# Rotary softplus attention layer followed by top-two mixture-of-experts feed-forward

A Trainium2 kernel in raw Bass, and a series of changes to it. Each change is traced through the code, then its result is given.

The kernel runs `attention` and then `experts`, each as one block with a separate program per engine; explicit semaphores order the engines within a block. Attention walks 256 steps over 16 head groups: PE writes scores into three two-bank `spsum` tensors, ACT takes exponentials into `prob`, PE accumulates values in `opsum`, and Pool or DVE normalises into `onorm`. Side jobs for projections, norms and routing share PSUM banks through the PE and DVE counters `s_full` and `s_free`. Finished rows sit in the double-buffered `ress`, from which Pool scatters each token to two slots of `disp_d`, counted by `s_scat`. The expert phase loads 640 rows per expert, multiplies them in high and low parts, adds the bias on DVE, and scatter-adds the results into `sum_d` before a final normalisation.

## The inputs

The reference program's inputs, by name, type and shape:

~~~text
L0_attn_x: float32 [4, 1024, 256]
L0_attn_wq: float32 [256, 256]
L0_attn_wk: float32 [256, 256]
L0_attn_wv: float32 [256, 256]
L0_attn_wo: float32 [256, 256]
L0_attn_pope_bias: float32 [16, 16]
L0_ffn_router_w: float32 [256, 8]
L0_ffn_router_b: float32 [8]
L0_ffn_w1: float32 [8, 256, 1024]
L0_ffn_b1: float32 [8, 1024]
L0_ffn_w2: float32 [8, 1024, 256]
L0_ffn_b2: float32 [8, 256]
~~~

## The kernel

This version passes the check below. Parts that the changes do not touch are left out, as marked.

~~~python
from contextlib import ExitStack
import concourse.bass as bass
from concourse import mybir
F32 = mybir.dt.float32
F32R = mybir.dt.float32r
BF16 = mybir.dt.bfloat16
I32 = mybir.dt.int32
ALU = mybir.AluOpType
ACT = mybir.ActivationFunctionType
AX = mybir.AxisListType
P = 128
BATCH, SEQ, DIM, HEADS = 4, 1024, 256, 16
HD = DIM // HEADS
EXPERTS, HIDDEN = 8, 1024
TOKENS = BATCH * SEQ
CAP = -(-TOKENS * 5 // (EXPERTS * 4))
SLOTS = EXPERTS * CAP
EPS = 1e-5
PI = 3.1415927410125732
KC = DIM // P
TB = SEQ // P
GH = 4
GROUPS = HEADS // GH
HALF = SEQ // 2
STEPS = 2 * TB
NG = BATCH * GROUPS
NSTEP = NG * STEPS
ROWS = 2 * HD
TERMS = ((0, 0), (0, 1), (1, 0))
BOUND = 60.0
ST = CAP // P
HK = HIDDEN // P
CH = CAP // 2
GATES = DIM
TOKEN = DIM + EXPERTS
WIDE = TOKEN + 1
OOB = 2 * SLOTS
def misc_schedule():
    at = {}
    def put(s, job):
        at.setdefault(s, []).append(job)
    for i in range(4):
# ... lines 43 to 76 left out
def softplus_steps(at):
    big = sorted(s for s in at if any(job[0] in ("qk", "v", "project") for job in at[s]))
    steps = {}
    for s in at:
        for job in at[s]:
            if job[0] == "qk":
                later = [h for h in big if s + 2 <= h <= s + TB]
                steps[4 * job[1] + job[2]] = later[0] if later and s >= 0 else s + 1
    steps[7] = 17
    return steps
UNITS = [(b, 0, TB) for b in range(BATCH - 1)] + [(BATCH - 1, 0, TB // 2), (BATCH - 1, TB // 2, TB)]
ORDER = [(blk // 2, blk % 2) for blk in range(2 * NG - 4)] + [(NG - 2, 0), (NG - 1, 0), (NG - 2, 1), (NG - 1, 1)]
LOOP = dict(project=(10, 12, 16, 18), rstd=20, norm=21, pairs=(22, 25, 27, 30), turn=(24, 26, 28, 31),
            router=(25, 27, 29, 32), exp=33, top=35, place=40)
TAIL = [LOOP] * (BATCH - 1) + [
    dict(project=(-10, -9, -7, -6), rstd=-4, norm=-4, pairs=(-4, -3), exp=-3, top=-3, place=0),
    dict(place=1)]
def build(nc, x_d, xT_d, wq_d, wk_d, wv_d, wo_d, bias_d, wr_d, br_d, w1_d, b1_d, w2_d, b2_d,
          trig_d, ident_d, tri_d, blocks_d, rev_d, base_d, blank_d, number_d, wop_d, woz_d, tile_d, out):
    jobs = misc_schedule()
    soft_at = softplus_steps(jobs)
    first, last = min(jobs), NSTEP + TAIL[-1]["place"] + 1
    number, n = {}, 0
    for s in range(first, last + 1):
        for job in jobs.get(s, ()):
            number[job] = n
            n += 1
    split_d = nc.dram_tensor("split_scratch", (2, BATCH, 2, HEADS, 2 * HD, SEQ), F32).ap()
    disp_d = nc.dram_tensor("dispatched", (SLOTS, WIDE), F32).ap()
    sum_d = nc.dram_tensor("sum_scratch", (TOKENS + CAP, DIM), F32).ap()
    with ExitStack() as both:
        sb2 = lambda name, shape, dt=F32: both.enter_context(nc.sbuf_tensor(name, shape, dt))
        ident = sb2("ident", [P, P])
        area_k = sb2("area_k", [P, KC * 2 * SEQ])
        area_q = sb2("area_q", [P, 2, 2, SEQ], F32R)
        area_s = sb2("area_s", [P, 2 * 2 * 2 * HALF], F32R)
        areas = (area_k, area_q, area_s)
        attention(nc, jobs, soft_at, number, first, last, x_d, xT_d, wq_d, wk_d, wv_d, wo_d, bias_d, wr_d,
                  br_d, trig_d, ident_d, tri_d, blocks_d, rev_d, base_d, blank_d, number_d, wop_d, woz_d, w1_d,
                  w2_d, split_d, disp_d, sum_d, ident, areas)
        experts(nc, w1_d, b1_d, w2_d, b2_d, tile_d, disp_d, sum_d, ident, areas, out)
# ... lines 118 to 124 left out
def attention(nc, jobs, soft_at, number, first, last, x_d, xT_d, wq_d, wk_d, wv_d, wo_d, bias_d, wr_d, br_d,
              trig_d, ident_d, tri_d, blocks_d, rev_d, base_d, blank_d, number_d, wop_d, woz_d, w1_d, w2_d,
              split_d, disp_d, sum_d, ident, areas):
    with ExitStack() as ctx:
        sb = lambda name, shape, dt=F32: ctx.enter_context(nc.sbuf_tensor(name, shape, dt))
        sem = lambda name: ctx.enter_context(nc.semaphore(name))
# ... lines 131 to 164 left out
        NPB, NSB = 4, 3
# ... lines 166 to 184 left out
        spsum = [ctx.enter_context(nc.psum_tensor(f"spsum{i}", [P, 2, HALF], F32)) for i in range(NSB)]
        opsum = ctx.enter_context(nc.psum_tensor("opsum", [P, HALF], F32))
        misc = ctx.enter_context(nc.psum_tensor("misc", [P, HALF], F32))
# ... lines 188 to 211 left out
        GEN = 2 * GH * TB
        NCONST = 9
# ... lines 214 to 216 left out
        banks = [misc, *(b[:, 0, :] for b in spsum)]
        def bank(job):
            n = number[job]
            if n < early:
                return banks[n % len(banks)]
            return banks[(n - late) % len(banks)] if n >= late else misc
        def last_bank(t):
            n = t - TB // 2
            return spsum[(2, 0)[n // 2]][:, n % 2, :]
        def jobs_at(s):
            return jobs.get(s, ())
        def softplus_at(s):
            return [u for u in sorted(soft_at) if soft_at[u] == s]
        def splits_at(s):
            return softplus_at(s - 1)
        def sums_at(s, part):
            if s in (NSTEP - 2 * TB + 1 + part, NSTEP - TB + 1 + part):
                return s // TB - 1
            s -= (2, 5)[part]
            return s // TB - 1 if TB <= s < NSTEP - 2 * TB and s % TB == 0 else None
# ... lines 237 to 239 left out
        def pairs_at(s):
            return [(u, i) for u, (b, t0, t1) in enumerate(UNITS) for i in range((t1 - t0) // 2)
                    if "pairs" in TAIL[u] and s == STEPS * GROUPS * (b + 1) + TAIL[u]["pairs"][i]]
        def tail_at(s, what):
            for u, (b, _, _) in enumerate(UNITS):
                if s == STEPS * GROUPS * (b + 1) + TAIL[u].get(what, TB * NSTEP):
                    return u
            return None
# ... lines 248 to 255 left out
        def stored(eng, c, i):
            if c:
                eng.wait_ge(s_store[i], 32 * c)
            else:
                eng.wait_ge(s_first[i], 32)
        def store(eng, c, i):
# ... lines 262 to 265 left out
            for part in range(2):
                eng.dma_start(split_d[qk, b, part, 8 * ct:8 * ct + 8, :, HALF * half:HALF * (half + 1)]
                              .rearrange("h (d t) n -> (h d) t n", t=2),
                              split[u % 2][:, part].bitcast(F32)
                              ).then_inc(s_store[i] if c else s_first[i], 16)
        def write_x1(eng, u, done):
            b, t0, t1 = UNITS[u]
            eng.wait_ge(s_x1, rows_ready[u + 1])
            eng.dma_start(sum_d[b * SEQ + P * t0:b * SEQ + P * t1].rearrange("(t p) d -> p t d", p=P),
                          ress[b % 2][:, t0:t1, 0:DIM]).then_inc(done, 16)
        @block.sync
        def _(sp):
            sp.dma_start(ang[:, 0, :], bias_d).then_inc(s_bias, 16)
            sp.dma_start(wqkv[:, 0], wq_d).then_inc(s_wqk, 16)
            sp.dma_start(xT, xT_d[0]).then_inc(s_xT, 16)
# ... lines 281 to 286 left out
            sp.dma_start(br[:], br_d.to_broadcast((P, EXPERTS))).then_inc(s_const, 16)
            sp.dma_start(ident[:], ident_d).then_inc(s_const, 16)
            sp.dma_start(tri_f[:], tri_d).then_inc(s_const, 16)
            sp.dma_start(blocks_f[:], blocks_d).then_inc(s_const, 16)
            sp.dma_start(rev[:].rearrange("p t e -> p (t e)"), rev_d).then_inc(s_const, 16)
            sp.dma_start(token_no[:], number_d).then_inc(s_const, 16)
            sp.dma_start(slot_base[:].rearrange("p t e -> p (t e)"), base_d).then_inc(s_const, 16)
            sp.dma_start(ress[0][:, :, 0:DIM], x_d[0]).then_inc(s_res, 16)
            def fill_half(n):
                for i in (2 * n, 2 * n + 1):
                    stored(sp, 0, i)
                cols = slice(HALF * n, HALF * (n + 1))
                for qk in range(2):
                    for part in range(2):
                        sp.dma_start(stacks[0][:, qk, part, cols].bitcast(F32),
                                     split_d[qk, 0, part, 0:GH, :, cols].rearrange("h r n -> (h r) n")
                                     ).then_inc(s_fill[0] if n else s_half, 16)
            def fill(grp):
                b, h0, par = grp // GROUPS, GH * (grp % GROUPS), grp % 2
                for i in range(4):
                    stored(sp, grp // 2, i)
                if grp >= 2:
                    sp.wait_ge(s_score, 2 * STEPS * (grp - 1))
                for qk in range(2):
                    for part in range(2):
# ... lines 312 to 315 left out
            def fill_crossed():
                grp, par = NG - 1, (NG - 1) % 2
                b, h0 = grp // GROUPS, GH * (grp % GROUPS)
                for i in range(4):
                    stored(sp, grp // 2, i)
                sp.wait_ge(s_score, 2 * STEPS * (grp - 1))
                for n in range(2):
                    cols = slice(HALF * n, HALF * (n + 1))
# ... lines 324 to 339 left out
            def gather_heads(blk):
# ... lines 341 to 343 left out
                if b >= 2 and blk % (2 * GROUPS) == 0:
                    sp.wait_ge(s_full, number["project", b - 2, 3] + 1)
                for j in range(GH):
                    r = (g % 2) * GH * HD + HD * j
# ... lines 348 to 355 left out
            for grp in range(NG):
# ... lines 357 to 369 left out
                if grp % GROUPS == 1 and b:
                    if b >= 2:
                        sp.wait_ge(s_scat, 16 * 2 * TB * (b - 1))
                        sp.wait_ge(s_x1d, 16 * (b - 1))
                    sp.dma_start(ress[b % 2][:, :, 0:DIM], x_d[b]).then_inc(s_res, 16)
                if grp == NG - 1:
                    sp.wait_ge(s_hi, NG * 2)
# ... lines 377 to 379 left out
            for u in range(len(UNITS)):
                if UNITS[u][0] == BATCH - 1:
                    write_x1(sp, u, s_x1l)
            sp.wait_ge(s_x1l, 16 * (len(UNITS) - BATCH + 1))
        @block.gpsimd
        def _(pool):
            pool.memset(row_ones[:].bitcast(F32), 1.0).then_inc(s_krow, 1)
            def clear_slots():
                pool.wait_ge(s_blank, 16)
                pool.dma_start(disp_d.rearrange("(t p) d -> p t d", p=P),
                               blank[:].unsqueeze(1).to_broadcast((P, SLOTS // P, WIDE))
# ... lines 391 to 394 left out
            def split_rest(c, i):
                u = 4 * c + i
                raw = raws[u % 2]
                pool.wait_ge(s_raw, u + 1)
                if c:
                    pool.wait_ge(s_full, number["norms", c - 1] + 1)
                if c:
                    pool.tensor_tensor(square[:, i], raw[:], raw[:], ALU.mult).then_inc(s_square, 1)
                pool.wait_ge(s_hi, u + 1)
                pool.tensor_tensor(split[u % 2][:, 1], embs[u % 2][:], split[u % 2][:, 0].bitcast(F32),
                                   ALU.subtract).then_inc(s_split, 1)
                if c:
                    store(pool, c, i)
            def save(u):
                if UNITS[u][0] < BATCH - 1:
                    write_x1(pool, u, s_x1d)
                pool.wait_ge(s_x1, rows_ready[u + 1])
                pool.wait_ge(s_idx, 2 * u + (2 if UNITS[u][0] < BATCH - 1 else 1))
                pool.wait_ge(s_zero, 32)
            def scatter_rows(u, t, k):
                pool.indirect_dma_start(
                    disp_d, bass.IndirectOffsetOnAxis(ap=scatter_idx[:, k, t:t + 1], axis=0),
                    ress[UNITS[u][0] % 2][:, t, :], None, bounds_check=SLOTS - 1,
                    oob_is_err=False).then_inc(s_scat, 16)
            def scatters_at(u, t):
                b, t0, t1 = UNITS[u]
                if b == BATCH - 1:
                    return ()
                pace = 4 if b < BATCH - 2 else 3
                return [n for n in range(2 * t0, 2 * t1) if t == 2 + pace * n // 2]
            def scatter(u, tiles):
                for k in range(2):
                    if k:
                        pool.wait_ge(s_idx, 2 * u + 2)
                    for t in tiles:
                        scatter_rows(u, t, k)
            def normalise(blk):
                if blk:
                    pool.wait_ge(s_aT, 16 * GH * blk)
                pool.wait_ge(s_sums, 2 * blk + 2)
                pool.tensor_tensor(onorm[:], oraw[:], oden[:], ALU.mult).then_inc(s_norm, 1)
            for s in range(first, last + 1):
                for u in splits_at(s):
                    split_rest(u // 4, u % 4)
                if s == 12:
                    clear_slots()
                if (blk := sums_at(s, 1)) is not None:
                    normalise(blk)
                for u, (b, t0, t1) in enumerate(UNITS):
                    t = s - (STEPS * GROUPS * (b + 1) + TAIL[u]["place"])
                    if t == 0:
                        save(u)
                    if b == BATCH - 1 and t == 0:
                        scatter(u, range(t0, t1))
                    for n in scatters_at(u, t):
                        pool.wait_ge(s_score, 2 * s)
                        scatter_rows(u, n // 2, n % 2)
            pool.wait_ge(s_scat, 16 * 2 * TB * BATCH)
            pool.wait_ge(s_x1d, 16 * (BATCH - 1))
        @block.scalar
        def _(act):
            done = [0]
            def chained(ins):
                done[0] += 1
                ins.then_inc(s_actchain, 1)
                act.wait_ge(s_actchain, done[0])
# ... lines 461 to 474 left out
            def first_square(u):
                act.wait_ge(s_raw, u + 1)
                act.activation(square[:, u], raws[u % 2][:], ACT.Square).then_inc(s_square, 1)
            def rstd_guess(u):
                _, t0, t1 = UNITS[u]
                act.wait_ge(s_var, u + 1)
                chained(act.activation(lnt[:, 1, t0:t1], lnt[:, 0, t0:t1], ACT.Ln))
                act.activation(lnt[:, 2, t0:t1], lnt[:, 1, t0:t1], ACT.Exp, scale=-0.5).then_inc(s_rstd, 1)
            def weight_halves():
# ... lines 484 to 486 left out
                act.copy(w1s[:, 0], raw1).then_inc(s_whi, 1)
                act.wait_ge(s_score, 2 * (NSTEP - TB))
                act.copy(w2s[:, 0], raw2).then_inc(s_whi, 1)
            def gates_exp(u):
                _, t0, t1 = UNITS[u]
                act.wait_ge(s_logit, u + 1)
                act.activation(rt[:, 0, t0:t1], rt[:, 1, t0:t1], ACT.Exp).then_inc(s_gexp, 1)
            for s in range(first, last + 1):
                if 0 <= s < NSTEP:
                    for u in (2 * s, 2 * s + 1):
                        act.wait_ge(s_score, u + 1)
                        if u >= NPB:
                            act.wait_ge(s_pv, (u - NPB) // 2 + 1)
# ... lines 500 to 521 left out
        def _(pe):
            def begin(job):
                n = number[job]
                if n >= late:
                    pe.wait_ge(s_free, max(n - len(banks) + 1, late))
                elif n >= early:
                    pe.wait_ge(s_free, n)
                elif n >= len(banks):
                    pe.wait_ge(s_free, n - len(banks) + 1)
            def run(job):
                kind, c, i = (*job, 0)[:3]
                misc = bank(job)
# ... lines 534 to 568 left out
                elif kind == "means":
                    pe.wait_ge(s_const, 16 * NCONST)
                    pe.wait_ge(s_krow, 1)
                    for k in range(KC):
                        ins = pe.matmul(misc[:, 0:EXPERTS], row_ones[:].bitcast(F32), wr[:, k, :],
# ... lines 574 to 595 left out
                elif kind == "router":
                    pe.wait_ge(s_free, number["turn", c, i] + 1)
                    for t in range(2):
                        for k in range(KC):
# ... lines 600 to 647 left out
            def aside(grp):
                with nc.body(f"shifted{grp}", parent=branched[grp], valid_engines=[pe.engine]):
                    group(grp, True)
                    pe.br(f"joined{grp}")
            def row_maxima(grp, s0):
                par = grp % 2
                pe.wait_ge(s_free, sum(len(jobs_at(i)) for i in range(first, s0)))
                filled(pe, grp)
                base = (GEN + 2) * grp
# ... lines 657 to 668 left out
                pe.wait_ge(g_free, base + GEN + 1)
                pe.transpose(misc[0:GH * TB, 0:P], gneg[:], ident[:]).then_inc(g_full, 1)
                pe.wait_ge(g_row, 16 * GH * (grp + 1))
                pe.wait_ge(s_krow, 1)
            def scores(s, shifted):
                (grp, qh), kt = ORDER[s // TB], s % TB
                par = grp % 2
                cols = slice(HALF * qh, HALF * (qh + 1))
                for i, (a, b) in enumerate(TERMS):
                    for j in range(GH):
# ... lines 679 to 684 left out
                        if i == 2 and not shifted and j % 2 == 1:
                            ins.then_inc(s_score, 1)
                if shifted:
                    for j in range(GH):
# ... lines 689 to 691 left out
                        if j % 2 == 1:
                            ins.then_inc(s_score, 1)
            def values(s):
                (grp, _), kt = ORDER[s // TB], s % TB
                b, h0 = grp // GROUPS, GH * (grp % GROUPS)
                if s % (STEPS * GROUPS) == 0:
                    pe.wait_ge(s_free, number["v", b, 3] + 1)
                pe.wait_ge(s_exp, 2 * s + 2)
                if kt == 0 and s >= TB:
                    pe.wait_ge(s_ofree, s // TB)
                for j in range(GH):
                    ins = pe.matmul(opsum[32 * j:32 * j + HD + 1, :], val[b % 2][:, kt, h0 + j, :],
                                    prob[(2 * s + j // 2) % NPB][:, HALF * (j % 2):HALF * (j % 2 + 1)],
                                    start=kt == 0, stop=kt == TB - 1)
                ins.then_inc(s_pv, 1)
            def last_tokens(t):
                tok = slice(P * t, P * (t + 1))
                for k in range(KC):
                    pe.matmul(last_bank(t)[:, 0:TOKEN], xT[:, k, tok], unit[:, k, :], start=k == 0, stop=False)
            def last_heads(t):
                if t > TB // 2:
                    last_tokens(t)
                pe.wait_ge(s_aT, 16 * GH * (2 * NG - 1))
                tok = slice(P * t, P * (t + 1))
                pe.matmul(last_bank(t)[:, 0:TOKEN], aTs[1][:, 0, tok], woT[:, 0, :], start=False, stop=False)
                pe.matmul(last_bank(t)[:, 0:TOKEN], aTs[1][0:P // 2, 1, tok], woT[0:P // 2, 1, :],
                          start=False, stop=False)
            def last_group(t):
                n = t - TB // 2
                pe.wait_ge(s_norm, 2 * NG + n // 2)
                pe.matmul(last_bank(t)[:, 0:TOKEN], onorm[:, P * n:P * (n + 1)], woz[:], start=False, stop=True
                          ).then_inc(s_last, 1)
            for s in range(first, last + 1):
                if s == 0:
                    pe.wait_ge(s_free, early)
                if 0 <= s < NSTEP:
                    if s % STEPS == 0 and s < NSTEP - STEPS:
                        if s:
                            filled(pe, s // STEPS)
                        else:
                            pe.wait_ge(s_half, 64)
                        choose(s // STEPS)
                    continue
                if s == NSTEP:
                    last_tokens(TB // 2)
                    values(s - 1)
                    for job in jobs_at(s):
                        run(job)
                    for t in range(TB // 2, TB - 1):
                        last_heads(t)
                    for t in range(TB // 2, TB - 2):
                        last_group(t)
                    last_heads(TB - 1)
                    for t in range(TB - 2, TB):
                        last_group(t)
                    continue
                for job in jobs_at(s):
                    run(job)
            pe.br("attention_done")
            for grp in range(NG - 1):
                aside(grp)
            nc.switch_bb("attention_done")
        @block.vector
        def _(dve):
            links = [0]
            def link(ins):
                links[0] += 1
                ins.then_inc(s_chain, 1)
                dve.wait_ge(s_chain, links[0])
            counts = {}
            def tell(ins, s):
                counts[s.name] = counts.get(s.name, 0) + 1
                ins.then_inc(s, 1)
                dve.wait_ge(s, counts[s.name])
            link(dve.memset(opsum[:], 0.0))
            dve.wait_ge(s_bias, 16)
            link(dve.tensor_scalar(ang[:, 1, :], ang[:, 0, :], -2 * PI, 0.0, ALU.max, ALU.min))
            link(dve.tensor_scalar(ang[:, 1, :], ang[:, 1, :], PI, None, ALU.add))
# ... lines 770 to 795 left out
            def split_unit(c, i):
                ct, qk, half = c % KC, i % 2, i // 2
                u = 4 * c + i
                raw, soft = raws[u % 2], softs[u % 2]
                dve.wait_ge(s_soft, u + 1)
                if c == 0:
                    if u >= 2:
                        dve.wait_ge(s_square, u - 1)
                    tell(dve.scalar_tensor_tensor(raw[:], bank(("qk", 0, i))[:], 0.0, soft[:], ALU.max, ALU.add),
                         s_raw)
                    dve.sem_inc(s_free, 1)
                    counts[s_free.name] = counts.get(s_free.name, 0) + 1
                else:
                    tell(dve.scalar_tensor_tensor(raw[:], raw[:], 0.0, soft[:], ALU.max, ALU.add), s_raw)
                table, emb = qtrig if qk == 0 else ktrig[:, ct], embs[u % 2]
                if u >= 2:
                    dve.wait_ge(s_split, u - 1)
                link(dve.tensor_tensor(emb[:], raw[:].unsqueeze(1).to_broadcast((P, 2, HALF)),
                                       table[:, :, HALF * half:HALF * (half + 1)], ALU.mult))
                if u >= 2:
                    v = u - 2
                    stored(dve, v // 4, v % 4)
                tell(dve.tensor_copy(split[u % 2][:, 0], emb[:]), s_hi)
            def read_out(job):
                kind, c, i = (*job, 0)[:3]
                if kind == "qk" and c == 0:
                    return
                misc = bank(job)
                dve.wait_ge(s_full, number[job] + 1)
                if kind == "qk":
                    u = 4 * c + i
# ... lines 827 to 866 left out
                elif kind == "tile":
                    b, t0, t1 = UNITS[c]
                    res = ress[b % 2]
                    if i == t0:
                        dve.wait_ge(s_res, 16 * BATCH)
                    link(dve.tensor_copy(rt[:, 2, i], misc[:, DIM:TOKEN]))
                    tell(dve.tensor_tensor(res[:, i, 0:DIM], misc[:, 0:DIM], res[:, i, 0:DIM], ALU.add), s_free)
# ... lines 874 to 892 left out
            def wide(a, n):
                return a.unsqueeze(2).to_broadcast((P, n, EXPERTS))
# ... lines 895 to 902 left out
            def last_outputs():
                blk = 2 * NG - 1
                dve.wait_ge(s_pv, TB * (blk + 1))
                dve.wait_ge(s_norm, blk)
                link(dve.stream_shuffle(oden[:], opsum[:], [HD] * 32))
                dve.wait_ge(s_aT, 16 * GH * blk)
                for half in range(2):
                    cols = slice(HALF // 2 * half, HALF // 2 * (half + 1))
                    link(dve.reciprocal(oden[:, cols], oden[:, cols]))
                    tell(dve.tensor_tensor(onorm[:, cols], opsum[:, cols], oden[:, cols], ALU.mult), s_norm)
            def last_unit():
                u = len(UNITS) - 1
                b, t0, t1 = UNITS[u]
                T = slice(t0, t1)
                link(dve.tensor_copy(ress[b % 2][:, T, TOKEN], token_no[:, TB * b + t0:TB * b + t1]))
                for t in range(t0, t1):
                    dve.wait_ge(s_last, t - t0 + 1)
                    link(dve.bn_stats(stats[:, t, :], last_bank(t)[:, 0:DIM]))
                    link(dve.bn_aggr(mv[:, t, :], stats[:, t, :]))
                    link(dve.tensor_copy(rt[:, 2, t], last_bank(t)[:, DIM:TOKEN]))
                tell(dve.tensor_scalar(lnt[:, 0, T], mv[:, T, 1], EPS, None, ALU.add), s_var)
                dve.wait_ge(s_rstd, u + 1)
                newton(dve, link, lnt[:, :, T])
                tell(dve.scalar_tensor_tensor(rs[:, 7, T], mv[:, T, 0], -1.0, lnt[:, 4, T], ALU.mult, ALU.mult),
                     s_scaled)
                logits(t0, t1)
                top_two(u)
            def norm(u):
                b, t0, t1 = UNITS[u]
                link(dve.tensor_copy(ress[b % 2][:, t0:t1, TOKEN],
# ... lines 933 to 962 left out
            def slots(u, pos):
# ... lines 964 to 973 left out
                if t0 == 0 and b:
                    dve.wait_ge(s_scat, 16 * 2 * TB * b)
                for k in range(2):
                    link(dve.tensor_tensor(rt[:, 10 + k, T], rt[:, 4 + k, T], rt[:, 9, T], ALU.mult))
# ... lines 978 to 984 left out
            def read_outputs(blk):
                dve.wait_ge(s_pv, TB * (blk + 1))
                if blk:
                    dve.wait_ge(s_norm, blk)
                tell(dve.tensor_copy(oraw[:], opsum[:]), s_ofree)
# ... lines 990 to 994 left out
            def general_maxima(grp):
                dve.wait_ge(s_flag, grp // 2 + 1)
                flag = dve.value_load(flags[0:1, grp // 2:grp // 2 + 1], min_val=0, max_val=P)
                with dve.If(flag > 0):
                    full, free = (GEN + 1) * grp, (GEN + 2) * grp
                    for m in range(GEN):
                        dve.wait_ge(g_full, full + m + 1)
                        dve.tensor_reduce(gmax[:, m:m + 1], misc[:], AX.X, ALU.max).then_inc(g_free, 1)
                    dve.wait_ge(g_free, free + GEN)
                    dve.tensor_reduce(gneg[:], gmax[:].rearrange("p (m h) -> p m h", h=2), AX.X, ALU.max,
                                      negate=True).then_inc(g_free, 1)
                    dve.wait_ge(g_full, full + GEN + 1)
                    dve.tensor_copy(grow[:], misc[0:GH * TB, 0:P]).then_inc(g_free, 1)
                    dve.wait_ge(g_free, free + GEN + 2)
                with dve.Else():
                    dve.sem_inc(g_free, GEN + 2)
            for s in range(first, last + 1):
                if 0 < s < NSTEP and s % TB == 0:
                    read_outputs(s // TB - 1)
                if s == NSTEP:
                    last_outputs()
                if 0 <= s < NSTEP - STEPS and s % STEPS == 0:
                    general_maxima(s // STEPS)
                if s == NSTEP - 2 * STEPS:
                    general_maxima(NG - 1)
                for job in jobs_at(s):
                    read_out(job)
                if s == NSTEP:
                    last_unit()
                for u in splits_at(s):
                    split_unit(u // 4, u % 4)
                if s == first + 1:
                    key_angles(0)
                if s == first + 3:
                    set_up()
                if s == 3:
                    key_angles(1)
                for part in range(2):
                    if sums_at(s, part) is not None:
                        sums(part)
                if (u := tail_at(s, "norm")) is not None:
                    norm(u)
                for u, i in pairs_at(s):
                    norm_pair(u, i)
                if (u := tail_at(s, "top")) is not None:
                    top_two(u)
            for n, (raw_w, parts_w) in enumerate(((raw1, w1s), (raw2, w2s))):
                dve.wait_ge(s_whi, n + 1)
                rows = raw_w.shape[1] // 2
                for part in (slice(0, rows), slice(rows, 2 * rows)):
                    dve.tensor_tensor(parts_w[:, 1, part], raw_w[:, part], parts_w[:, 0, part].bitcast(F32),
                                      ALU.subtract)
def newton(dve, link, lnt):
    link(dve.tensor_tensor(lnt[:, 3, :], lnt[:, 2, :], lnt[:, 2, :], ALU.mult))
    link(dve.tensor_tensor(lnt[:, 3, :], lnt[:, 3, :], lnt[:, 0, :], ALU.mult))
    link(dve.tensor_scalar(lnt[:, 3, :], lnt[:, 3, :], -0.5, 1.5, ALU.mult, ALU.add))
    link(dve.tensor_tensor(lnt[:, 4, :], lnt[:, 2, :], lnt[:, 3, :], ALU.mult))
def experts(nc, w1_d, b1_d, w2_d, b2_d, tile_d, disp_d, sum_d, ident, areas, out):
    with ExitStack() as ctx:
        sb = lambda name, shape, dt=F32: ctx.enter_context(nc.sbuf_tensor(name, shape, dt))
        sem = lambda name: ctx.enter_context(nc.semaphore(name))
        raw1, raw2, w1s_0, w2s_0 = weight_views(areas)
# ... lines 1057 to 1068 left out
        NH = 3
# ... lines 1070 to 1082 left out
        CHUNKS = [(0, 0, TB // 2), (0, TB // 2, TB)]
        CHUNKS += [(b, 0, TB) for b in range(1, BATCH - 1)]
        CHUNKS += [(BATCH - 1, 0, TB // 2), (BATCH - 1, TB // 2, TB)]
        def share(n, eighths):
            _, t0, t1 = CHUNKS[n]
            return range(*(t0 + (t1 - t0) * i // 8 for i in eighths))
        POOL_SHARE, ACT_SHARE = (0, 3), (3, 8)
        hp = [ctx.enter_context(nc.psum_tensor(f"hp{i}", [P, 2, HALF], F32)) for i in range(2)]
        yp = [ctx.enter_context(nc.psum_tensor(f"yp{i}", [P, HALF], F32)) for i in range(2)]
        tp = [ctx.enter_context(nc.psum_tensor(f"tp{i}", [P, HALF], F32)) for i in range(2)]
        s_b1, s_bias, s_tile = sem("s_b1"), sem("s_bias2"), sem("s_tile")
        s_w1, s_w1hi, s_w1lo = sem("s_w1"), sem("s_w1hi"), sem("s_w1lo")
        s_w2, s_w2hi, s_w2lo = sem("s_w2"), sem("s_w2hi"), sem("s_w2lo")
        s_rows = [sem(f"s_rows{i}") for i in range(2)]
        s_first = [sem(f"s_first_rows{t}") for t in range(ST)]
        s_turn, s_xhi, s_turned = sem("s_turn"), sem("s_xhi"), sem("s_turned")
        s_h, s_gelu, s_hhi, s_hid = sem("s_h"), sem("s_gelu"), sem("s_hhi"), sem("s_hid")
        s_y, s_biased, s_eo, s_add = sem("s_y"), sem("s_biased"), sem("s_eo"), sem("s_add")
        s_index = sem("s_index")
        s_donep = sem("s_done_pool")
        s_load = [sem(f"s_load{n}") for n in range(len(CHUNKS))]
        s_var, s_rstd = sem("s_var2"), sem("s_rstd2")
        s_shift, s_donea, s_out = sem("s_shift"), sem("s_done_act"), sem("s_out")
        s_chain, s_actchain = sem("s_chain2"), sem("s_actchain2")
        block = ctx.enter_context(nc.Block())
        TURNS = ((0,), (1,), (2,), (3,), (4,))
        @block.sync
        def _(sp):
            def load_rows(e):
                if e >= 2:
                    sp.wait_ge(s_index, e - 1)
                sp.dma_start(rows[e % 2], disp_d[e * CAP:(e + 1) * CAP].rearrange("(t p) d -> p t d", p=P)
                             ).then_inc(s_rows[e % 2], 16)
            def load_weights(e):
                if e >= 2:
                    sp.wait_ge(s_w1lo, KC * (e - 1))
                sp.dma_start(raw1, w1_d[e].rearrange("(k p) n -> p k n", p=P)).then_inc(s_w1, 16)
                if e >= 2:
                    sp.wait_ge(s_w2lo, KC * (e - 1))
                sp.dma_start(raw2, w2_d[e].rearrange("(k p) n -> p k n", p=P)).then_inc(s_w2, 16)
            for t in range(ST):
                sp.dma_start(rows[0][:, t], disp_d[P * t:P * (t + 1)]).then_inc(s_first[t], 16)
            sp.dma_start(b1[:], b1_d).then_inc(s_b1, 16)
            sp.dma_start(tile_no[:], tile_d).then_inc(s_tile, 16)
            load_rows(1)
            load_weights(1)
            sp.dma_start(b2[:].rearrange("p e d -> p (e d)"), b2_d.to_broadcast((P, EXPERTS * DIM))
                         ).then_inc(s_bias, 16)
            for e in range(2, EXPERTS):
                load_rows(e)
                load_weights(e)
            sp.wait_ge(s_add, 16 * ST * EXPERTS)
            for n, (b, t0, t1) in enumerate(CHUNKS):
# ... lines 1136 to 1138 left out
            for n, (b, t0, t1) in enumerate(CHUNKS):
                sp.wait_ge(s_donea, n + 1)
                sp.wait_ge(s_donep, n + 1)
                sp.dma_start(out[b, P * t0:P * t1].rearrange("(p t) d -> p t d", p=P),
                             y[b][:, t0:t1, :]).then_inc(s_out, 16)
            sp.wait_ge(s_out, 16 * len(CHUNKS))
        @block.gpsimd
        def _(pool):
            for e in range(EXPERTS):
                pool.wait_ge(s_index, e + 1)
                if e:
                    pool.wait_ge(s_add, 16 * ST * e)
                for t in range(ST):
                    pool.wait_ge(s_eo, ST * e + t + 1)
                    pool.indirect_dma_start(
                        sum_d, bass.IndirectOffsetOnAxis(ap=add_idx[e % 2][:, t:t + 1], axis=0),
                        eo[e % 2][:, t, :], None, bounds_check=TOKENS + CAP - 1,
                        compute_op=ALU.add).then_inc(s_add, 16)
            for n, (b, _, _) in enumerate(CHUNKS):
                pool.wait_ge(s_shift, n + 1)
                for t in share(n, POOL_SHARE):
                    ins = pool.tensor_scalar(y[b][:, t, :], y[b][:, t, :], lnt[b][:, 4, t:t + 1],
# ... lines 1161 to 1163 left out
        def _(pe):
            def turn(e, t):
                n = ST * e + t
                if e:
                    pe.wait_ge(s_rows[e % 2], 16 * ((e + 1) // 2))
                else:
                    pe.wait_ge(s_first[t], 16)
                if n >= 2:
                    pe.wait_ge(s_turned, n - 1)
                for k in range(KC):
                    ins = pe.transpose(tp[n % 2][:, P * k:P * (k + 1)],
                                       rows[e % 2][:, t, P * k:P * (k + 1)], ident[:])
                ins.then_inc(s_turn, 1)
            for t in range(ST):
                turn(0, t)
            for e in range(EXPERTS):
                if e:
                    pe.wait_ge(s_w1lo, KC * e)
                for m in range(HK):
                    n = HK * e + m
                    if n >= 2:
                        pe.wait_ge(s_gelu, n - 1)
                    for h in range(2):
# ... lines 1187 to 1213 left out
        def _(act):
            def first_half(e):
                act.wait_ge(s_w1, 16 * e)
                if e >= 2:
                    act.wait_ge(s_h, HK * (e - 1))
                act.copy(w1s[e % 2][:, 0], raw1).then_inc(s_w1hi, 1)
# ... lines 1220 to 1224 left out
            act.preload_act_table(ACT.Gelu)
            act.wait_ge(s_b1, 16)
            for e in range(EXPERTS):
                for m in range(HK):
# ... lines 1229 to 1252 left out
            def normalise(n):
                b = CHUNKS[n][0]
                act.wait_ge(s_shift, n + 1)
                for t in share(n, ACT_SHARE):
                    ins = act.activation(y[b][:, t, :], y[b][:, t, :], ACT.Identity,
                                         bias=lnt[b][:, 5, t:t + 1], scale=lnt[b][:, 4, t:t + 1])
                ins.then_inc(s_donea, 1)
# ... lines 1260 to 1265 left out
        def _(dve):
            links = [0]
            def link(ins):
                links[0] += 1
                ins.then_inc(s_chain, 1)
                dve.wait_ge(s_chain, links[0])
            def turned(e, t):
                n = ST * e + t
                if t == 0 and e >= 2:
                    dve.wait_ge(s_h, HK * (e - 1))
                dve.wait_ge(s_turn, n + 1)
                src = tp[n % 2][:, 0:DIM].rearrange("p (k n) -> p k n", k=KC)
                hi, lo = (xe[e % 2][:, i, :, P * t:P * (t + 1)] for i in range(2))
                dve.tensor_copy(hi, src).then_inc(s_xhi, 1)
                dve.wait_ge(s_xhi, n + 1)
                dve.tensor_tensor(lo, src, hi.bitcast(F32), ALU.subtract).then_inc(s_turned, 1)
            def remainder(e, t):
                k = t % KC
                if t < KC:
                    dve.wait_ge(s_w1hi, e)
                    dve.tensor_tensor(w1s[e % 2][:, 1, k], raw1[:, k], w1s[e % 2][:, 0, k].bitcast(F32),
                                      ALU.subtract).then_inc(s_w1lo, 1)
                elif t < 2 * KC:
                    part = slice(HK // KC * k, HK // KC * (k + 1))
                    dve.wait_ge(s_w2hi, e)
                    dve.tensor_tensor(w2s[e % 2][:, 1, part], raw2[:, part],
                                      w2s[e % 2][:, 0, part].bitcast(F32), ALU.subtract
                                      ).then_inc(s_w2lo, 1)
            def index(e):
                if e:
                    dve.wait_ge(s_rows[e % 2], 16 * ((e + 1) // 2))
                else:
                    dve.wait_ge(s_tile, 16)
                    for t in range(ST):
                        dve.wait_ge(s_first[t], 16)
                token = rows[e % 2][:, :, TOKEN]
                if e >= 2:
                    dve.wait_ge(s_add, 16 * ST * (e - 1))
                link(dve.tensor_copy(gate[e % 2][:], rows[e % 2][:, :, GATES + e]))
                link(dve.scalar_tensor_tensor(extra[:], token, float(TOKENS), tile_no[:],
                                              ALU.is_ge, ALU.mult))
                dve.tensor_tensor(add_idx[e % 2][:], extra[:], token, ALU.add).then_inc(s_index, 1)
                dve.wait_ge(s_index, e + 1)
            for t in range(ST):
                turned(0, t)
            for e in range(EXPERTS):
                for m in range(HK):
                    n = HK * e + m
                    dve.wait_ge(s_gelu, n + 1)
                    if m == 0 and e:
                        dve.wait_ge(s_y, ST * e)
                    dve.tensor_copy(hids[:, 0, m], hraw[n % NH][:]).then_inc(s_hhi, 1)
                    dve.wait_ge(s_hhi, n + 1)
                    dve.tensor_tensor(hids[:, 1, m], hraw[n % NH][:], hids[:, 0, m].bitcast(F32),
                                      ALU.subtract).then_inc(s_hid, 1)
                    if m == 1:
                        index(e)
                for t in range(ST):
                    if e + 1 < EXPERTS:
                        for tt in TURNS[t]:
                            turned(e + 1, tt)
                        remainder(e + 1, t)
                    n = ST * e + t
                    dve.wait_ge(s_y, n + 1)
                    if n == 0:
                        dve.wait_ge(s_bias, 16)
                    if n >= 2:
                        dve.wait_ge(s_eo, n - 1)
                    dve.tensor_tensor(biased[n % 2][:], yp[n % 2][:, 0:DIM], b2[:, e, :], ALU.add
                                      ).then_inc(s_biased, 1)
            def variances(n):
                b, t0, t1 = CHUNKS[n]
                dve.wait_ge(s_load[n], 16)
                for t in range(t0, t1):
                    ins = dve.bn_stats(stats[n % 2][:, t, :], y[b][:, t, :])
# ... lines 1341 to 1358 left out
def kernel(L0_attn_x, L0_attn_wq, L0_attn_wk, L0_attn_wv, L0_attn_wo, L0_attn_pope_bias,
# ... lines 1360 to 1363 left out
    def parts(a):
        a = np.asarray(a)
        return np.ascontiguousarray(a.reshape(-1, P, a.shape[1]).transpose(1, 0, 2))
# ... lines 1367 to 1375 left out
    arrays = {
# ... lines 1377 to 1389 left out
        "trig": np.ascontiguousarray(np.tile(trig, (P // HD, 1, 1))),
# ... lines 1391 to 1393 left out
        "rev": np.tile(EXPERTS - e, (P, TB)).astype(np.float32),
        "base": np.tile(e * CAP - 1, (P, TB)).astype(np.float32),
# ... lines 1396 to 1399 left out
        "tile": np.tile(P * np.arange(ST, dtype=np.float32), (P, 1)),
    }
    nc = bacc.Bacc("TRN2", target_bir_lowering=False, num_devices=1)
    args = [nc.dram_tensor(f"in_{n}", a.shape, mybir.dt.from_np(a.dtype), kind="ExternalInput").ap()
            for n, a in arrays.items()]
    out = nc.dram_tensor("out", (BATCH, SEQ, DIM), F32, kind="ExternalOutput").ap()
# ... lines 1406 to 1409 left out
~~~

## The check

Each version is built for the chip and then run in the instruction-level simulator with its race detector on. The run must end, and the outputs must be finite and agree with the reference within bounds. A version can fail by a data race (a PSUM bank conflict among them), a semaphore race, a deadlock, NaN or inf, wrong values, a read of memory that it has not written, or a refusal by the build. The simulator fills memory that was never written with NaN and refuses most reads of bytes that still belong to an earlier tile.

## Change 1, to the kernel above

~~~diff
--- before.py
+++ after.py
@@ -86,10 +86,10 @@
     return steps
 UNITS = [(b, 0, TB) for b in range(BATCH - 1)] + [(BATCH - 1, 0, TB // 2), (BATCH - 1, TB // 2, TB)]
 ORDER = [(blk // 2, blk % 2) for blk in range(2 * NG - 4)] + [(NG - 2, 0), (NG - 1, 0), (NG - 2, 1), (NG - 1, 1)]
-LOOP = dict(project=(10, 12, 16, 18), rstd=20, norm=21, pairs=(22, 25, 27, 30), turn=(24, 26, 28, 31),
+LOOP = dict(project=(10, 12, 16, 18), rstd=19, norm=21, pairs=(22, 25, 27, 30), turn=(24, 26, 28, 31),
             router=(25, 27, 29, 32), exp=33, top=35, place=40)
 TAIL = [LOOP] * (BATCH - 1) + [
-    dict(project=(-10, -9, -7, -6), rstd=-4, norm=-4, pairs=(-4, -3), exp=-3, top=-3, place=0),
+    dict(project=(-10, -9, -7, -6), rstd=-4, norm=-4, pairs=(-4, -3), exp=-3, top=-3, place=-2),
     dict(place=1)]
 def build(nc, x_d, xT_d, wq_d, wk_d, wv_d, wo_d, bias_d, wr_d, br_d, w1_d, b1_d, w2_d, b2_d,
           trig_d, ident_d, tri_d, blocks_d, rev_d, base_d, blank_d, number_d, wop_d, woz_d, tile_d, out):
@@ -444,11 +444,10 @@
                     t = s - (STEPS * GROUPS * (b + 1) + TAIL[u]["place"])
                     if t == 0:
                         save(u)
-                    if b == BATCH - 1 and t == 0:
+                    if b < BATCH - 1 and t % 2 == 0 and t0 <= t // 2 < t1:
+                        scatter(u, (t // 2,))
+                    elif b == BATCH - 1 and t == 0:
                         scatter(u, range(t0, t1))
-                    for n in scatters_at(u, t):
-                        pool.wait_ge(s_score, 2 * s)
-                        scatter_rows(u, n // 2, n % 2)
             pool.wait_ge(s_scat, 16 * 2 * TB * BATCH)
             pool.wait_ge(s_x1d, 16 * (BATCH - 1))
         @block.scalar
@@ -735,8 +734,6 @@
                 if s == NSTEP:
                     last_tokens(TB // 2)
                     values(s - 1)
-                    for job in jobs_at(s):
-                        run(job)
                     for t in range(TB // 2, TB - 1):
                         last_heads(t)
                     for t in range(TB // 2, TB - 2):
@@ -744,7 +741,6 @@
                     last_heads(TB - 1)
                     for t in range(TB - 2, TB):
                         last_group(t)
-                    continue
                 for job in jobs_at(s):
                     run(job)
             pe.br("attention_done")
@@ -1013,14 +1009,13 @@
                     read_outputs(s // TB - 1)
                 if s == NSTEP:
                     last_outputs()
+                    last_unit()
                 if 0 <= s < NSTEP - STEPS and s % STEPS == 0:
                     general_maxima(s // STEPS)
                 if s == NSTEP - 2 * STEPS:
                     general_maxima(NG - 1)
                 for job in jobs_at(s):
                     read_out(job)
-                if s == NSTEP:
-                    last_unit()
                 for u in splits_at(s):
                     split_unit(u // 4, u % 4)
                 if s == first + 1:
@@ -1090,7 +1085,7 @@
         hp = [ctx.enter_context(nc.psum_tensor(f"hp{i}", [P, 2, HALF], F32)) for i in range(2)]
         yp = [ctx.enter_context(nc.psum_tensor(f"yp{i}", [P, HALF], F32)) for i in range(2)]
         tp = [ctx.enter_context(nc.psum_tensor(f"tp{i}", [P, HALF], F32)) for i in range(2)]
-        s_b1, s_bias, s_tile = sem("s_b1"), sem("s_bias2"), sem("s_tile")
+        s_b1, s_bias = sem("s_b1"), sem("s_bias2")
         s_w1, s_w1hi, s_w1lo = sem("s_w1"), sem("s_w1hi"), sem("s_w1lo")
         s_w2, s_w2hi, s_w2lo = sem("s_w2"), sem("s_w2hi"), sem("s_w2lo")
         s_rows = [sem(f"s_rows{i}") for i in range(2)]
@@ -1123,7 +1118,7 @@
             for t in range(ST):
                 sp.dma_start(rows[0][:, t], disp_d[P * t:P * (t + 1)]).then_inc(s_first[t], 16)
             sp.dma_start(b1[:], b1_d).then_inc(s_b1, 16)
-            sp.dma_start(tile_no[:], tile_d).then_inc(s_tile, 16)
+            sp.dma_start(tile_no[:], tile_d).then_inc(s_bias, 16)
             load_rows(1)
             load_weights(1)
             sp.dma_start(b2[:].rearrange("p e d -> p (e d)"), b2_d.to_broadcast((P, EXPERTS * DIM))
@@ -1295,7 +1290,6 @@
                 if e:
                     dve.wait_ge(s_rows[e % 2], 16 * ((e + 1) // 2))
                 else:
-                    dve.wait_ge(s_tile, 16)
                     for t in range(ST):
                         dve.wait_ge(s_first[t], 16)
                 token = rows[e % 2][:, :, TOKEN]
@@ -1308,6 +1302,7 @@
                 dve.wait_ge(s_index, e + 1)
             for t in range(ST):
                 turned(0, t)
+            dve.wait_ge(s_bias, 32)
             for e in range(EXPERTS):
                 for m in range(HK):
                     n = HK * e + m
@@ -1327,8 +1322,6 @@
                         remainder(e + 1, t)
                     n = ST * e + t
                     dve.wait_ge(s_y, n + 1)
-                    if n == 0:
-                        dve.wait_ge(s_bias, 16)
                     if n >= 2:
                         dve.wait_ge(s_eo, n - 1)
                     dve.tensor_tensor(biased[n % 2][:], yp[n % 2][:, 0:DIM], b2[:, e, :], ALU.add
~~~

This change retimes `rstd` and `place`, issues the earlier batches' scatters as a pair per tile on even steps without the `s_score` wait, moves PE's `NSTEP` jobs after `last_group` and DVE's `last_unit` before `read_out`, and merges `s_tile` into `s_bias`. Two things are to be checked: whether PE and DVE can finish step `NSTEP` in their new orders, and whether `s_bias` at 32 covers `tile_no` and `b2`.

At step `NSTEP`, 256, PE's `values(255)` and its `last_heads` and `last_group` calls wait for `s_exp` at 512, `s_aT` at 16 * 4 * 31 = 1984, and `s_norm` at 32 and 33. DVE's `last_outputs` waits for `s_pv` at 256, which `values(255)` supplies, for the same `s_aT`, and for `s_norm` at 31. Those 31 are Pool's `normalise` calls for blocks 0 to 30, the last at step 250, ahead of `save(3)` at 254. `last_outputs` then adds the two counts up to 33. `last_unit` waits for `s_last` at 1 to 4, one per `last_group`. A job of this step stands behind that chain on both engines, so neither engine waits for something the other has placed later.

`s_bias` receives 16 from `tile_no` and 16 from `b2`. A value of 32 needs both full increments, so both loads have landed. SP reaches the `b2` load through `load_rows(1)` and `load_weights(1)`, whose waits apply only for `e >= 2`. DVE waits for 32 before the expert loop, ahead of `index(0)` and the first bias addition. The earlier batches' scatters need no `s_score`: `save` has by then waited for `s_x1`, for both `s_idx` counts of the unit and for `s_zero`.

Verdict: it passes the check.

Result: the version passed the check.

## Change 2, on top of change 1

~~~diff
--- before.py
+++ after.py
@@ -411,23 +411,16 @@
                 pool.wait_ge(s_x1, rows_ready[u + 1])
                 pool.wait_ge(s_idx, 2 * u + (2 if UNITS[u][0] < BATCH - 1 else 1))
                 pool.wait_ge(s_zero, 32)
-            def scatter_rows(u, t, k):
-                pool.indirect_dma_start(
-                    disp_d, bass.IndirectOffsetOnAxis(ap=scatter_idx[:, k, t:t + 1], axis=0),
-                    ress[UNITS[u][0] % 2][:, t, :], None, bounds_check=SLOTS - 1,
-                    oob_is_err=False).then_inc(s_scat, 16)
-            def scatters_at(u, t):
-                b, t0, t1 = UNITS[u]
-                if b == BATCH - 1:
-                    return ()
-                pace = 4 if b < BATCH - 2 else 3
-                return [n for n in range(2 * t0, 2 * t1) if t == 2 + pace * n // 2]
             def scatter(u, tiles):
-                for k in range(2):
-                    if k:
+                last, res = UNITS[u][0] == BATCH - 1, ress[UNITS[u][0] % 2]
+                for k, t in ([(k, t) for k in range(2) for t in tiles] if last else
+                             [(k, t) for t in tiles for k in range(2)]):
+                    if last and k and t == tiles[0]:
                         pool.wait_ge(s_idx, 2 * u + 2)
-                    for t in tiles:
-                        scatter_rows(u, t, k)
+                    pool.indirect_dma_start(
+                        disp_d, bass.IndirectOffsetOnAxis(ap=scatter_idx[:, k, t:t + 1], axis=0),
+                        res[:, t, :], None, bounds_check=SLOTS - 1,
+                        oob_is_err=False).then_inc(s_scat, 16)
             def normalise(blk):
                 if blk:
                     pool.wait_ge(s_aT, 16 * GH * blk)
~~~

This change removes `scatter_rows` and `scatters_at` and rewrites `scatter` as one loop over `(k, t)` pairs, ordered by `k` for the last batch and by tile for the others. Two things are to be checked: whether every scatter with `k` equal to 1 is issued only after `s_idx` covers its half of `scatter_idx`, and whether each `(k, t)` pair is issued exactly once so that `s_scat` reaches its total.

For units 0 to 2, `save(u)` runs at t = 0 and waits for `s_idx` at `2 * u + 2`, both counts of the unit. The first `scatter(u, (t // 2,))` follows it in Pool's program, so the pairs with `k` equal to 1 need no further wait. For units 3 and 4, `save` waits only for 7 and 9. There `last` is true and the list holds all tiles with `k` 0, then all with `k` 1. The test `last and k and t == tiles[0]` is true once, at tile 0 for unit 3 and tile 4 for unit 4, and waits for 8 and 10 before the first such scatter.

Units 0 to 2 are called at even t from 0 to 14, eight tiles with two pairs each, or 48 scatters. Their steps, 104 to 118, 168 to 182 and 232 to 246, all lie inside the loop. Units 3 and 4 are called once, at steps 254 and 257, with 4 * 2 pairs each. That gives 64 scatters of 16, and 1024 equals `16 * 2 * TB * BATCH`.

Verdict: it passes the check.

Result: the version passed the check.

## Change 3, on top of change 2

~~~diff
--- before.py
+++ after.py
@@ -713,6 +713,8 @@
                 pe.wait_ge(s_norm, 2 * NG + n // 2)
                 pe.matmul(last_bank(t)[:, 0:TOKEN], onorm[:, P * n:P * (n + 1)], woz[:], start=False, stop=True
                           ).then_inc(s_last, 1)
+            pe.wait_ge(s_krow, 1)
+            idle_products(pe, spsum[2][:, 1][:, 0:P], row_ones[:].bitcast(F32), 14)
             for s in range(first, last + 1):
                 if s == 0:
                     pe.wait_ge(s_free, early)
@@ -736,6 +738,8 @@
                         last_group(t)
                 for job in jobs_at(s):
                     run(job)
+            pe.wait_ge(s_scat, 16 * (2 * TB * BATCH - 3))
+            idle_products(pe, spsum[1][:, 0, 0:P], ident, 12)
             pe.br("attention_done")
             for grp in range(NG - 1):
                 aside(grp)
@@ -1032,6 +1036,9 @@
                 for part in (slice(0, rows), slice(rows, 2 * rows)):
                     dve.tensor_tensor(parts_w[:, 1, part], raw_w[:, part], parts_w[:, 0, part].bitcast(F32),
                                       ALU.subtract)
+def idle_products(pe, bank, square, count):
+    for _ in range(count):
+        pe.matmul(bank, square[:], square[:], start=True, stop=True)
 def newton(dve, link, lnt):
     link(dve.tensor_tensor(lnt[:, 3, :], lnt[:, 2, :], lnt[:, 2, :], ALU.mult))
     link(dve.tensor_tensor(lnt[:, 3, :], lnt[:, 3, :], lnt[:, 0, :], ALU.mult))
@@ -1162,6 +1169,7 @@
                     ins = pe.transpose(tp[n % 2][:, P * k:P * (k + 1)],
                                        rows[e % 2][:, t, P * k:P * (k + 1)], ident[:])
                 ins.then_inc(s_turn, 1)
+            idle_products(pe, yp[1][:, 0:P], ident, 8)
             for t in range(ST):
                 turn(0, t)
             for e in range(EXPERTS):
~~~

This change adds `idle_products`, matrix products whose results go unused, on PE before the attention loop, after that loop behind a wait on `s_scat`, and at the start of `experts`. Two things are to be checked: whether the `s_scat` threshold, three scatters below the total, is a value that scatters in flight reach in a determined order, and whether `spsum[2][:, 1]` is free when the first products write it.

`s_scat` totals 64 scatters of 16, or 1024, and PE waits for 16 * 61 = 976. Units 0 to 2 account for 768, and `slots` waits for that value before unit 3's indices are written. Pool then issues eight scatters for unit 3 at step 254 and eight for unit 4 at step 257. Between the two groups it waits for `s_x1`, `s_idx` and `s_zero`, never for `s_scat`, so all sixteen can be in flight together.

The Trainium skill's DMA page says that each of the 16 engines posts its own +1 when its share lands, and that the engines finish independently. The 208 increments above 768 can therefore come from the first thirteen scatters, from the last thirteen, or from parts of all sixteen. The wait does not identify which scatters have completed, and that is a semaphore race. The products behind it are unused, so a chip's outputs would not suffer; the check's rule is what breaks.

The first products write `spsum[2][:, 1]` before any score. Early jobs take `misc` and the `[:, 0]` halves, and ACT's score reads wait for `s_score`, so that bank is free.

Verdict: it fails with a semaphore race.

Result: the version failed with a semaphore race.

~~~text
SemaphoreRace: PE (I-8858) waits for semaphore $157 s_scat >= 976, which can be met by Pool (I-1261) (incremented it to 784), Pool (I-1264) (incremented it to 800), Pool (I-1267) (incremented it to 816), Pool (I-1270) (incremented it to 832), Pool (I-1274) (incremented it to 848), Pool (I-1277) (incremented it to 864), Pool (I-1280) (incremented it to 880), Pool (I-1283) (incremented it to 896), Pool (I-1289) (incremented it to 912), Pool (I-1292) (incremented it to 928), Pool (I-1295) (incremented it to 944), Pool (I-1298) (incremented it to 960), Pool (I-1302) (incremented it to 976) and also by Pool (I-1270) (incremented it to 832), Pool (I-1274) (incremented it to 848), Pool (I-1277) (incremented it to 864), Pool (I-1280) (incremented it to 880), Pool (I-1283) (incremented it to 896), Pool (I-1289) (incremented it to 912), Pool (I-1292) (incremented it to 928), Pool (I-1295) (incremented it to 944), Pool (I-1298) (incremented it to 960), Pool (I-1302) (incremented it to 976), Pool (I-1305) (incremented it to 992), Pool (I-1308) (incremented it to 1008), Pool (I-1311) (incremented it to 1024): on hardware the wait may pass after either.
~~~

## Change 4, to the kernel above

~~~diff
--- before.py
+++ after.py
@@ -1123,7 +1123,7 @@
             for t in range(ST):
                 sp.dma_start(rows[0][:, t], disp_d[P * t:P * (t + 1)]).then_inc(s_first[t], 16)
             sp.dma_start(b1[:], b1_d).then_inc(s_b1, 16)
-            sp.dma_start(tile_no[:], tile_d).then_inc(s_tile, 16)
+            sp.dma_start(tile_no[:], tile_d).then_inc(s_bias, 16)
             load_rows(1)
             load_weights(1)
             sp.dma_start(b2[:].rearrange("p e d -> p (e d)"), b2_d.to_broadcast((P, EXPERTS * DIM))
~~~

This change makes the load of `tile_no` in `experts` increment `s_bias` in place of `s_tile`, leaving the DVE waits as they are. Two things are to be checked: whether the `s_bias` wait for 16 before the first bias addition guarantees that `b2` has landed, and whether the `s_tile` wait in `index` has an increment that satisfies it.

`s_bias` now receives two increments of 16, from `tile_no` and from the later load of `b2`. DVE still waits for 16 under `if n == 0`, which the `tile_no` load alone can supply, so `b2` is no longer guaranteed there. That addition stands in the `for t in range(ST)` loop, after all eight `m` iterations of expert 0.

`index(0)` is called earlier, at `m == 1`, and begins with `dve.wait_ge(s_tile, 16)`. The line that supplied this count was the `tile_no` load, and it now names `s_bias`, so `s_tile` stays at 0 and DVE stops. The increment of `s_index` is further down in the same `index(0)` and never happens.

Pool's first action for expert 0 is `pool.wait_ge(s_index, e + 1)`, a wait for 1, so it issues no scatter-add. SP gets through the `b2` load, then stops in `load_rows(2)` at `s_index` 1. DVE has produced `s_hid` only for `m` 0 and 1, so expert 0 cannot finish. The run deadlocks before the unsafe bias addition is reached.

Verdict: it deadlocks.

Result: the version deadlocked.

~~~text
DeadlockException: Deadlock detected!
simulate(): machine quiescent with 31 timeline(s) still parked — deadlock:
  core 0 I-23684: parked on SemWait { wait: SyncWait { sync_type: semaphore, id: 190, ant_name: Some("s_index"), wait_mode: sem_ge_imm, wait_value: Some(1), wait_reg: None }, receive_overhead_ns: 0 }
  core 0 I-23748: parked on SemWait { wait: SyncWait { sync_type: semaphore, id: 190, ant_name: Some("s_index"), wait_mode: sem_ge_imm, wait_value: Some(1), wait_reg: None }, receive_overhead_ns: 8 }
  core 0 I-24050: parked on DeviceAcquire { device: Engine { engine: PE, component: WAIT_STAGE }, role: OTHER, parts: DeviceParts { mask: 65535, mode: 0 } }
[cut]
~~~

## Change 5, on top of change 2

~~~diff
--- before.py
+++ after.py
@@ -713,6 +713,8 @@
                 pe.wait_ge(s_norm, 2 * NG + n // 2)
                 pe.matmul(last_bank(t)[:, 0:TOKEN], onorm[:, P * n:P * (n + 1)], woz[:], start=False, stop=True
                           ).then_inc(s_last, 1)
+            pe.wait_ge(s_krow, 1)
+            idle_products(pe, spsum[2][:, 1][:, 0:P], row_ones[:].bitcast(F32), 14)
             for s in range(first, last + 1):
                 if s == 0:
                     pe.wait_ge(s_free, early)
@@ -736,6 +738,8 @@
                         last_group(t)
                 for job in jobs_at(s):
                     run(job)
+            pe.wait_ge(s_idx, 2 * len(UNITS))
+            idle_products(pe, spsum[1][:, 0, 0:P], ident, 36)
             pe.br("attention_done")
             for grp in range(NG - 1):
                 aside(grp)
@@ -1032,6 +1036,9 @@
                 for part in (slice(0, rows), slice(rows, 2 * rows)):
                     dve.tensor_tensor(parts_w[:, 1, part], raw_w[:, part], parts_w[:, 0, part].bitcast(F32),
                                       ALU.subtract)
+def idle_products(pe, bank, square, count):
+    for _ in range(count):
+        pe.matmul(bank, square[:], square[:], start=True, stop=True)
 def newton(dve, link, lnt):
     link(dve.tensor_tensor(lnt[:, 3, :], lnt[:, 2, :], lnt[:, 2, :], ALU.mult))
     link(dve.tensor_tensor(lnt[:, 3, :], lnt[:, 3, :], lnt[:, 0, :], ALU.mult))
@@ -1162,6 +1169,7 @@
                     ins = pe.transpose(tp[n % 2][:, P * k:P * (k + 1)],
                                        rows[e % 2][:, t, P * k:P * (k + 1)], ident[:])
                 ins.then_inc(s_turn, 1)
+            idle_products(pe, yp[1][:, 0:P], ident, 8)
             for t in range(ST):
                 turn(0, t)
             for e in range(EXPERTS):
~~~

This change adds `idle_products`, matrix products whose results go unused, on PE before the attention loop, after it behind a wait for `s_idx` to reach `2 * len(UNITS)`, and at the start of `experts`. Two things are to be checked: whether `spsum[1][:, 0]` has no remaining reader when that wait passes, and whether `s_idx` can reach that count from PE work already issued.

`spsum[1][:, 0]` holds scores until ACT has taken their exponentials. ACT handles u = 510 and 511 at step 255, and `values(255)` waits on PE for `s_exp` at 2 * 255 + 2 = 512 before the new wait is reached. The final tiles use `last_bank`, which is `spsum[2]` for tiles 4 and 5 and `spsum[0]` for 6 and 7, so `bn_stats` and the copies in `last_unit` touch other banks. DVE's `read_out` calls of earlier steps precede `last_unit` in its program, and no entry of `TAIL` puts a project, turn or router job at `NSTEP` or later. The products therefore overwrite finished data.

`2 * len(UNITS)` is 10, the count Pool's `scatter` also needs for unit 4. DVE gets there through `last_unit`, which needs `s_last` at 4 and `s_rstd` at 5. PE issued all four `last_group` calls at step `NSTEP`, before this wait, and their `s_norm` 33 comes from `last_outputs`. `s_rstd` follows from the `s_var` that `last_unit` itself tells. Nothing in this chain needs the products, so PE is released.

In `experts` the products into `yp[1]` precede PE's real work there, and DVE reads that bank only after `s_y`.

Verdict: it passes the check.

Result: the version passed the check.

## Change 6, on top of change 2

~~~diff
--- before.py
+++ after.py
@@ -713,6 +713,8 @@
                 pe.wait_ge(s_norm, 2 * NG + n // 2)
                 pe.matmul(last_bank(t)[:, 0:TOKEN], onorm[:, P * n:P * (n + 1)], woz[:], start=False, stop=True
                           ).then_inc(s_last, 1)
+            pe.wait_ge(s_krow, 1)
+            idle_products(pe, spsum[2][:, 1][:, 0:P], row_ones[:].bitcast(F32), 14)
             for s in range(first, last + 1):
                 if s == 0:
                     pe.wait_ge(s_free, early)
@@ -736,6 +738,8 @@
                         last_group(t)
                 for job in jobs_at(s):
                     run(job)
+            pe.wait_ge(s_idx, 2 * len(UNITS))
+            idle_products(pe, spsum[1][:, 0, 0:P], ident, 36)
             pe.br("attention_done")
             for grp in range(NG - 1):
                 aside(grp)
@@ -1032,6 +1036,9 @@
                 for part in (slice(0, rows), slice(rows, 2 * rows)):
                     dve.tensor_tensor(parts_w[:, 1, part], raw_w[:, part], parts_w[:, 0, part].bitcast(F32),
                                       ALU.subtract)
+def idle_products(pe, bank, square, count):
+    for _ in range(count):
+        pe.matmul(bank, square[:], square[:], start=True, stop=True)
 def newton(dve, link, lnt):
     link(dve.tensor_tensor(lnt[:, 3, :], lnt[:, 2, :], lnt[:, 2, :], ALU.mult))
     link(dve.tensor_tensor(lnt[:, 3, :], lnt[:, 3, :], lnt[:, 0, :], ALU.mult))
@@ -1162,6 +1169,7 @@
                     ins = pe.transpose(tp[n % 2][:, P * k:P * (k + 1)],
                                        rows[e % 2][:, t, P * k:P * (k + 1)], ident[:])
                 ins.then_inc(s_turn, 1)
+            idle_products(pe, yp[1][:, 0:P], ident, 8)
             for t in range(ST):
                 turn(0, t)
             for e in range(EXPERTS):
@@ -1295,7 +1303,6 @@
                 dve.wait_ge(s_index, e + 1)
             for t in range(ST):
                 turned(0, t)
-            dve.wait_ge(s_bias, 32)
             for e in range(EXPERTS):
                 for m in range(HK):
                     n = HK * e + m
@@ -1315,6 +1322,8 @@
                         remainder(e + 1, t)
                     n = ST * e + t
                     dve.wait_ge(s_y, n + 1)
+                    if n == 0:
+                        dve.wait_ge(s_bias, 16)
                     if n >= 2:
                         dve.wait_ge(s_eo, n - 1)
                     dve.tensor_tensor(biased[n % 2][:], yp[n % 2][:, 0:DIM], b2[:, e, :], ALU.add
~~~

This change adds `idle_products` at three points on PE and replaces the DVE wait for `s_bias` at 32 before the expert loop with a wait for 16 before the first bias addition. Two things are to be checked: whether `spsum[1][:, 0]` has no remaining reader once the `s_idx` wait passes, and whether `tile_no` and `b2` have each landed before `index` and the bias addition read them.

Before the `s_idx` wait, PE has passed `values(255)` and its wait for `s_exp` at 512, which covers the exponentials of all 256 steps. `last_bank` names `spsum[2]` and `spsum[0]`, so `last_unit` reads no part of `spsum[1]`. The products after the wait disturb nothing there.

`tile_no` is loaded by an SP DMA that increments `s_bias`. Its first reader is `index(0)`, in the `scalar_tensor_tensor` that multiplies by `tile_no[:]`. With the wait for 32 gone, the only loads that `index(0)` waits for are the row loads, through the five `s_first` semaphores. It runs at `m == 1` of expert 0. The only `s_bias` wait left stands under `if n == 0`, after all eight `m` iterations. So DVE reads `tile_no` with no wait on the semaphore of the load that writes it, which is a data race.

The remaining wait holds a second fault: 16 can come from `tile_no` while `b2` is still loading, since the two share `s_bias` and only 32 covers both. It is met later, because `index(0)` precedes the first bias addition in DVE's program.

Verdict: it fails with a data race.

Result: the version failed with a data race.

~~~text
RaceCondition: Single-core race (core 0)
READ(tile_no) without proper synchronization with prior op WRITE(tile_no) that updates s_bias2 to 16, but this READ only waited on s_bias2 >= 0. The prior op is SDMA packets on HWDGE queue of SP (qSPDynamicHW) engines 0,1,2,3,4,5,6,7,8,9,10,11,12,13,14,15 (#239 on engine 0).
Prior Instruction I-23689 :  SP DMACopy out=[dt.float32@tile_no_set:[[5, 128], [1, 5]]] in=[dt.float32@in_tile_set:[[5, 128], [1, 5]]] queue=qSPDynamicHW mode=Copy oob_is_err=True cce_op=AluOpType.bypass single_packet=False ant_dge_precooked=True  update:S[s_bias2]+=16
[cut]
~~~
